# A change to a kernel

A Trainium2 kernel in raw Bass. Each change is traced through the code before it is run; then its result is given, and at the end why.

## The inputs

From the reference program:

~~~python
kernel_name = 'mk_xattn_ffn_d2_seqx_r4_43a457'
~~~

The reference program's inputs, by name, type and shape:

~~~text
x: float32 [16, 256, 256]
ctx_1024: float32 [16, 256, 256]
L0_xattn_igate_w: float32 [8, 768]
L0_xattn_igate_b: float32 [8]
L0_xattn_fgate_w: float32 [8, 768]
L0_xattn_fgate_b: float32 [8]
L0_xattn_ln_scale: float32 [256]
L0_ffn_gate_w: float32 [16, 256]
L0_ffn_Wg: float32 [16, 512, 256]
L0_ffn_Wu: float32 [16, 512, 256]
L0_ffn_Wd: float32 [16, 256, 512]
L0_ffn_Ws_g: float32 [512, 256]
L0_ffn_Ws_u: float32 [512, 256]
L0_ffn_Ws_d: float32 [256, 512]
L1_ffn_Wg: float32 [256, 8]
L1_ffn_bg: float32 [8]
L1_ffn_W1: float32 [8, 256, 1024]
L1_ffn_b1: float32 [8, 1024]
L1_ffn_W2: float32 [8, 1024, 256]
L1_ffn_b2: float32 [8, 256]
L1_ffn_gamma: float32 [256]
L1_ffn_beta: float32 [256]
~~~

## The kernel

This version passes the check below. Parts that the changes do not touch are left out, as marked.

~~~python
import numpy as np
import concourse.bass as bass
from concourse import mybir
from contextlib import ExitStack
FP = mybir.dt.float32
BF = mybir.dt.bfloat16
U32 = mybir.dt.uint32
I32 = mybir.dt.int32
FR = mybir.dt.float32r
ALU = mybir.AluOpType
ACT = mybir.ActivationFunctionType
AX = mybir.AxisListType
B, S, D, NH = 16, 256, 256, 8
N = B * S
E0, F0, CAP = 16, 512, 32
E1, H1 = 8, 1024
NT = N // 128
TS = 256
TILES = (2 * N + E1 * (TS - 1)) // TS
# ... lines 20 to 26 stand in the diff
    def up(self, *key, by=1):
        self.n += by
        self.at[key] = self.n
        return self.sem, by
    def of(self, *key):
        if not self.end:
            return self.sem, 1
        return self.sem, self.at[key]
    def all(self):
        return self.sem, self.end or 1
class Bank:
    def __init__(self, t):
        self.t, self.until = t, None
    def take(self, sig, *key):
        was, self.until = self.until, (sig, key)
        return was[0].of(*was[1]) if was else None
class Turns:
    def __init__(self, banks):
        self.banks, self.i, self.got = banks, -1, {}
    def take(self, use, sig, *key):
# ... lines 47 to 49 left out
        return bank.t, bank.take(sig, *key)
    def of(self, *use):
        return self.got.get(use, self.banks[0].t)
# ... lines 53 to 59 left out
def build(nc, A, out):
    ctx = ExitStack()
    with ctx:
        sigs = []
        def sig(name):
            s = Sig(ctx.enter_context(nc.semaphore(name)))
            sigs.append(s)
            return s
        def ring(name, n):
            return [sig(f"{name}{i}") for i in range(n)]
# ... lines 70 to 72 left out
        dH = dram("dH", [N, D])
        dACC = dram("dACC", [N, D])
        dZ = dram("dZ", [N + TS, D])
        dSL = dram("dSL", [SLROWS, 16])
        dOUT = dram("dOUT", [N + TS, D])
# ... lines 78 to 81 left out
        def in_turn(bs):
            turns.append(Turns(bs))
# ... lines 84 to 87 left out
            def sb(self, name, shape, dt=FP):
                return self.st.enter_context(nc.sbuf_tensor(name, shape, dt))
            def ring(self, name, n, shape, dt=FP):
                return [self.sb(f"{name}{i}", shape, dt) for i in range(n)]
        def rows(b):
            return slice(256 * b, 256 * b + 256)
        def by_chunk(t):
            return t.rearrange("(c p) d -> p c d", p=128)
        def to_all(a, n):
            return a.rearrange("(a n) -> a n", a=1).to_broadcast([128, n])
# ... lines 98 to 107 left out
        const_g = sig("const_pool")
# ... lines 109 to 116 left out
        pint = M1.sb("pint", [128, 2], I32)
# ... lines 118 to 155 left out
        gw_ld, small_ld, ws_ld, rw_ld = sig("gate_w_loaded"), sig("small_loaded"), sig("shared_w_loaded"), sig("router_w_loaded")
# ... lines 157 to 160 left out
        nM_st = sig("max_stored")
# ... lines 162 to 164 left out
        pe_prep, pe_att = sig("pe_prep"), sig("pe_attend")
        pe_tail, pe_ffn = sig("pe_tail"), sig("pe_shared")
        v_w, a_w = sig("dve_weights"), sig("act_weights")
        v_prep, v_att, v_tail = sig("dve_prep"), sig("dve_attend"), sig("dve_tail")
        v_ffn, v_rt = sig("dve_shared"), sig("dve_route")
        a_prep, a_att, a_tail = sig("act_prep"), sig("act_attend"), sig("act_tail")
        a_ffn, a_rt = sig("act_shared"), sig("act_route")
        g_prep, g_att, g_tail, g_ffn = sig("pool_prep"), sig("pool_attend"), sig("pool_tail"), sig("pool_shared")
# ... lines 173 to 184 left out
        def pe_stage1(pe):
# ... lines 186 to 196 left out
            def gates(g):
                bank, was = misc.take(("gate", g), v_prep, "rows", g)
# ... lines 199 to 280 left out
            def up(p, f, m):
                if p or f:
                    pe.wait_ge(*(a_ffn.of("gelu", *prev(p, f)) if m == 0 else v_ffn.of("gf", *prev(p, f))))
                if f == 0 and m == 0:
                    pe.wait_ge(*v_tail.of(2 * p + 1, "Hl"))
                    if p == 0:
                        pe.wait_ge(*v_w.of("ws", 2))
                n = 0
                for w, x in ((wsh, Hh), (wsh, Hl), (wsl, Hh)):
                    for k in range(2):
                        ins = pe.matmul(banks[4 + m].t[:, :], w[:, m, 512 * k + 128 * f:512 * k + 128 * f + 128],
                                        x[p % 2][:, k, :], start=n == 0, stop=n == 5)
                        n += 1
                ins.then_inc(*pe_ffn.up("up", p, f, m))
# ... lines 295 to 402 left out
        def dve_stage1(v):
# ... lines 404 to 416 left out
            def norm_q(b):
                s = qsm[b % 2]
                v.wait_ge(*g_prep.of("r", b))
                for c in range(2):
                    ins = v.tensor_scalar(xp[b % 4][:, c, :], xp[b % 4][:, c, :], s[:, c, 6:7], s[:, c, 8:9], ALU.subtract, ALU.mult)
                ins.then_inc(*v_prep.up("q", b))
            def forget_1(g):
                v.wait_ge(*pe_prep.of("gate", g))
                if g == 0:
                    v.wait_ge(*small_ld.all())
                bank = misc.of("gate", g)
                v.tensor_scalar(r_z[:, :], bank[:, 256:512], gb[:, 1:2], None, ALU.add).then_inc(*v_prep.up("z0", g))
                v.tensor_scalar(r_ig[:, :], bank[:, 0:256], gb[:, 0:1], None, ALU.add).then_inc(*v_prep.up("rows", g))
                v.wait_ge(*v_prep.of("z0", g))
                v.scalar_tensor_tensor(out=r_e[:, :], in0=r_z[:, :], scalar=-1.0, in1=r_z[:, :],
                                       op0=ALU.mult, op1=ALU.min).then_inc(*v_prep.up("e", g))
            def forget_2(g):
# ... lines 434 to 437 left out
                v.tensor_tensor_scan(r_cs[:, :], ones[:, 0:256], r_z[:, :], 0.0, ALU.mult, ALU.add).then_inc(*v_prep.up("cs", g))
# ... lines 439 to 443 left out
                v.tensor_scalar(r_nM[:, :], r_M[:, :], -1.0, None, ALU.mult).then_inc(*v_prep.up("nM", g))
                v.tensor_tensor(r_t[:, :], r_cs[:, :], r_M[:, :], ALU.add).then_inc(*v_prep.up("t", g))
            def weigh_scores(b, c):
# ... lines 447 to 449 left out
                for k in range(2):
                    s0 = 256 * c + 128 * k
                    d = Dm[b % 2][:, c, 4 * k:4 * k + 4, :]
                    v.tensor_tensor(d, quad[:, :, s0:s0 + 128], d, ALU.mult).then_inc(*v_att.up("C", b, c, k))
            def mask_state(b):
                v.wait_ge(*pe_att.of("KV", b))
                v.tensor_tensor(KV[b % 2][:, :, :, :], quad[:, 2, 0:264].rearrange("p (k h d) -> p k h d", k=2, h=4),
                                hm4[:, :].unsqueeze(1).unsqueeze(3).to_broadcast([128, 2, 4, 33]), ALU.mult).then_inc(*v_att.up("KV", b))
            def add_state(b):
                v.wait_ge(*pe_att.of("qKV", b))
                o = Oo[b % 2][:, 1, :, :]
                v.tensor_tensor(o, quad[:, 3, 0:264].rearrange("p (h d) -> p h d", h=8),
                                cols[b // 4 % 2][:, 5, heads(b)].unsqueeze(2).to_broadcast([128, 8, 33]), ALU.mult).then_inc(*v_att.up("O", b))
# ... lines 463 to 465 left out
            def tail_heads(b):
# ... lines 467 to 469 left out
                v.scalar_tensor_tensor(out=n_[:, 0, :, :], in0=o[:, :, :, 32], scalar=-1.0, in1=o[:, :, :, 32],
                                       op0=ALU.mult, op1=ALU.max).then_inc(*v_tail.up(b, "abs"))
# ... lines 472 to 477 left out
                v.tensor_tensor(h1[b % 2][:, :, :].rearrange("p c (h d) -> p (c h) d", h=8),
                                o[:, :, :, :].rearrange("p c h d -> p (c h) d")[:, :, 0:32],
                                n_[:, 0, :, :].rearrange("p c h -> p (c h)").unsqueeze(2).to_broadcast([128, 16, 32]),
                                ALU.mult).then_inc(*v_tail.up(b, "h"))
# ... lines 482 to 492 left out
                for c in range(2):
                    ins = v.scalar_tensor_tensor(out=h1[b % 2][:, c, :], in0=h1[b % 2][:, c, :], scalar=s[:, 0, c, 6:7],
                                                 in1=lns[:, :], op0=ALU.subtract, op1=ALU.mult)
                ins.then_inc(*v_tail.up(b, "hw"))
            def tail_residual(b):
# ... lines 498 to 501 left out
                for c in range(2):
                    ins = v.scalar_tensor_tensor(out=x1[b % 6][:, c, :], in0=h1[b % 2][:, c, :], scalar=s[:, 0, c, 8:9],
                                                 in1=xr[b % 2][:, c, :], op0=ALU.mult, op1=ALU.add)
# ... lines 505 to 513 left out
            def tail_norm(b):
# ... lines 515 to 519 left out
                for c in range(2):
                    ins = v.tensor_scalar(Ht[b % 2][:, c, :], x1[b % 6][:, c, :], s[:, 1, c, 6:7], s[:, 1, c, 8:9], ALU.subtract, ALU.mult)
# ... lines 522 to 527 left out
            def gate_up(p, f):
# ... lines 529 to 532 left out
                v.tensor_tensor(gf[:, :], gs[f % 2][:, :], banks[5].t[:, :], ALU.mult).then_inc(*v_ffn.up("gf", p, f))
            def add_down(p, tt):
                sum_down(v, p, tt)
            def route_max(r):
# ... lines 537 to 542 left out
                v.tensor_tensor(l3, l3, sm1[:, :].unsqueeze(2).to_broadcast([128, 16, E0]), ALU.subtract).then_inc(*v_rt.up("sub", r))
            def route_prob(r):
# ... lines 545 to 550 left out
                v.tensor_tensor(l3, l3, sm1[:, :].unsqueeze(2).to_broadcast([128, 16, E0]), ALU.mult).then_inc(*v_rt.up("prob", r))
            def route_pick(r, rounds=range(4)):
# ... lines 553 to 558 left out
                v.tensor_scalar(bof[:, :], pint[:, 1:2], float(2048 * r), None, ALU.add)
# ... lines 560 to 583 left out
            def gate_weights():
                v.wait_ge(*gw_ld.all())
# ... lines 586 to 588 left out
            def other_weights():
                v.wait_ge(*rw_ld.all())
# ... lines 591 to 693 left out
        def act_stage1(a):
# ... lines 695 to 778 left out
            for s in STEPS1:
# ... lines 780 to 819 left out
                else:
# ... lines 821 to 832 left out
                    if s == -3:
                        for m in range(3):
                            a.wait_ge(*ws_ld.all())
# ... lines 836 to 848 left out
        def pool_stage1(g):
# ... lines 850 to 854 left out
            g.iota(pint[:, 0:1], [[0, 1]], base=0, channel_multiplier=1).then_inc(*const_g.up("pint"))
# ... lines 856 to 859 left out
            g.affine_select(out=ident[:, :], in_=ident[:, :], compare_op=ALU.not_equal, fill=1.0,
                            base=0, pattern=[[-1, 128]], channel_multiplier=1).then_inc(*const_g.up("id"))
            g.affine_select(out=hm4[:, :], in_=ones[:, 0:4], compare_op=ALU.is_ge, fill=0.0,
                            base=0, pattern=[[-32, 4]], channel_multiplier=1).then_inc(*const_g.up("hm0"))
            g.affine_select(out=tri[:, :], in_=ones[:, 0:128], compare_op=ALU.is_ge, fill=0.0,
                            base=0, pattern=[[1, 128]], channel_multiplier=-1).then_inc(*const_g.up("tri"))
            g.wait_ge(*const_g.of("hm0"))
            g.affine_select(out=hm4[:, :], in_=hm4[:, :], compare_op=ALU.is_ge, fill=0.0,
                            base=31, pattern=[[32, 4]], channel_multiplier=-1)
            g.affine_select(out=stri[:, :], in_=ones[:, 0:128], compare_op=ALU.is_gt, fill=0.0,
                            base=0, pattern=[[1, 128]], channel_multiplier=-1).then_inc(*const_g.up("stri"))
            def rsqrt(s, sig_, what, b):
                g.tensor_scalar(s[:, :, 9:10], s[:, :, 7:8], EPS, None, ALU.add).then_inc(*sig_.up(what + "+", b))
                g.wait_ge(*sig_.of(what + "+", b))
                g.tensor_tensor(s[:, :, 8:9], s[:, :, 9:10], mhalf[:, :].unsqueeze(1).to_broadcast([128, 2, 1]),
# ... lines 875 to 878 left out
            def weigh_v(b):
# ... lines 880 to 883 left out
                g.tensor_tensor(wV[b % 2][:, :, :], V[b % 2][:, 0, :, :],
                                cols[b // 4 % 2][:, 4, heads(b)].unsqueeze(2).to_broadcast([128, 8, 33]), ALU.mult).then_inc(*g_att.up("wV", b))
            def causal(b, c):
# ... lines 887 to 889 left out
                g.affine_select(out=m, in_=m, compare_op=ALU.is_ge, fill=-1e30, base=0,
                                pattern=[[0, NH], [1, 128]], channel_multiplier=-1).then_inc(*g_att.up("M", b, c))
# ... lines 892 to 932 left out
        def sp_stage1(sp):
            def x_in(b):
                if b >= 4:
                    sp.wait_ge(*pe_prep.of("q", b - 4))
                sp.dma_start(xp[b % 4][:, :, :], by_chunk(A["x"][rows(b), :])).then_inc(*xp_ld[b % 4].up(b, by=16))
            def ctxT_in(b):
                if b >= 8:
                    sp.wait_ge(*pe_att.of("S", b - 8))
                sp.dma_start(cT[b % 8][:, :, :], A["ctxT"][:, rows(b)].rearrange("(k p) t -> p k t", p=128)
                             ).then_inc(*cT_ld[b % 8].up(b, by=16))
            def ctx_in(b):
                if b >= 2:
                    sp.wait_ge(*pe_att.of("KV", b - 2))
                sp.dma_start(cb[b % 2][:, :, :], by_chunk(A["ctx"][rows(b), :])).then_inc(*cb_ld[b % 2].up(b, by=16))
            def residual_in(b):
                if b >= 2:
                    sp.wait_ge(*v_tail.of(b - 2, "x1"))
                sp.dma_start(xr[b % 2][:, :, :], by_chunk(A["x"][rows(b), :])).then_inc(*xr_ld[b % 2].up(b, by=16))
# ... lines 951 to 961 left out
            def h_out(b):
                sp.wait_ge(*v_tail.of(b, "Ht"))
                sp.dma_start(by_chunk(dH[rows(b), :]), Ht[b % 2][:, :, :]).then_inc(*H_st[b % 2].up(b, by=16))
# ... lines 965 to 1017 left out
            for s in (*acc_st, *H_st):
                sp.wait_ge(*s.all())
        M1.st.close()
        M3 = Mem()
        W1 = M3.sb("W1", [128, E1, 2, H1])
        M2 = Mem()
        wraw = [M2.ring(f"wraw{m}", (2, 2, 1)[m], [128, 1024]) for m in range(3)]
        ewh = [M2.ring(f"ewh{m}", 2, [128, 1024], FR) for m in range(3)]
        ewl = [M2.ring(f"ewl{m}", 2, [128, 1024], FR) for m in range(3)]
        xe = M2.ring("xe", 2, [128, 4, D])
        xeh = M2.ring("xeh", 2, [128, 2, 512], FR)
        xel = M2.ring("xel", 2, [128, 2, 512], FR)
        eg = M2.ring("eg", 2, [128, 512])
        egf = M2.ring("egf", 2, [128, 512])
# ... lines 1032 to 1037 stand in the diff
        w1_ld = sig("w1_loaded")
        pe_ex, v_ex, a_ex = sig("pe_expert"), sig("dve_expert"), sig("act_expert")
        tb_ex = in_turn(banks[4:6])
        yb_ex = in_turn(banks[6:8])
        g0_ld = ring("first_x_gathered", 4)
        BPS = ((0,), (1,), (2, 3), ())
# ... lines 1044 to 1052 left out
            def up(x, f, m):
                bank = banks[2 * m + f % 2]
                was = bank.take(*((a_ex, "gelu", x, f) if m == 0 else (v_ex, "gf", x, f)))
                if was:
                    pe.wait_ge(*was)
                if f == 0:
                    pe.wait_ge(*v_ex.of("w", x, m))
                if f == 0 and m == 0:
                    pe.wait_ge(*v_ex.of("xl", x, 3))
                n = 0
                for a_, b_ in ((ewh, xeh), (ewl, xeh), (ewh, xel)):
                    for k in range(2):
                        ins = pe.matmul(bank.t[:, :], a_[m][x % 2][:, 512 * k + 128 * f:512 * k + 128 * f + 128],
                                        b_[x % 2][:, k, :], start=n == 0, stop=n == 5)
                        n += 1
                ins.then_inc(*pe_ex.up("up", x, f, m))
# ... lines 1069 to 1094 left out
        def dve_stage2(v):
# ... lines 1096 to 1104 left out
            def gate_up(x, f):
                v.wait_ge(*a_ex.of("gelu", x, f))
                v.wait_ge(*pe_ex.of("up", x, f, 1))
                v.tensor_tensor(egf[f % 2][:, :], eg[f % 2][:, :], banks[2 + f % 2].t[:, :], ALU.mult).then_inc(*v_ex.up("gf", x, f))
# ... lines 1109 to 1117 left out
            for x in range(E0):
                for f in range(4):
                    gate_up(x, f)
                    h_low(x, f)
                    if x + 1 < E0:
                        for bp in BPS[f]:
                            x_low(x + 1, bp)
                        if f < 2:
# ... lines 1126 to 1131 stand in the diff
                a.wait_ge(*ew_ld[m][x % len(wraw[m])].of(x))
                if x >= 2:
                    a.wait_ge(*pe_ex.of(*(("up", x - 2, 3, m) if m < 2 else ("dn", x - 2, 3))))
                a.copy(ewh[m][x % 2][:, :], raw[:, :]).then_inc(*a_ex.up("w", x, m))
            def x_high(x, bp):
                a.wait_ge(*pe_ex.of("x", x, bp))
# ... lines 1138 to 1175 left out
        def pool_stage2(g):
# ... lines 1177 to 1188 left out
                                     in_=ye[x % 2][:, tt, :], in_offset=None, compute_op=ALU.add).then_inc(*sc_st[tt].up(x, by=16))
            g.wait_ge(*v_rt.of("idx", 1))
            for s in H_st:
                g.wait_ge(*s.all())
            gather(0)
            gather(1)
# ... lines 1195 to 1200 stand in the diff
        def expert_w_in(sp, x, m):
            ring_ = len(wraw[m])
            if x >= ring_:
                sp.wait_ge(*v_ex.of("w", x - ring_, m))
            sp.dma_start(wraw[m][x % ring_][:, :].rearrange("p (k f) -> p k f", k=4 if m == 2 else 2),
                         A[("Wg", "Wu", "Wd")[m]][x].rearrange("(k p) f -> p k f", p=128)
                         ).then_inc(*ew_ld[m][x % ring_].up(x, by=16))
        def sp_stage2(sp):
            def w_load(x, m):
                expert_w_in(sp, x, m)
            w_load(1, 2)
            for x in range(E0):
# ... lines 1213 to 1218 stand in the diff
                    w_load(x + 2, 2)
        M2.st.close()
        FULL, PARTS = 2 * N // TS, E1 - 1
        VISITS = FULL + PARTS
# ... lines 1223 to 1230 stand in the diff
        gam = M6.sb("gam", [128, D])
        bet = M6.sb("bet", [128, D])
        M4 = Mem()
        before = M4.sb("before", [128, NT + 1, 8])
        rt3 = M4.ring("rt3", 2, [128, 5, 4, 8])
        c3T = M4.ring("c3T", 2, [128, 2, 512])
        mask3 = M4.sb("mask3", [128, 3, 128])
# ... lines 1238 to 1245 stand in the diff
        ti = M4.sb("ti", [128, FULL], I32)
        t256 = M4.sb("t256", [128, FULL])
        S3 = M4.ring("S3", 4, [128, 3, 128])
        x2 = M4.ring("x2", 4, [128, 4, D])
        z3 = M4.ring("z3", 3, [128, 4, D])
        Q3 = M4.ring("Q3", 2, [128, 4, D])
        zT = M4.ring("zT", 2, [128, 2, 512])
        xsm = M4.ring("xsm", 2, [128, 4, 16])
        zsm = M4.ring("zsm", 2, [128, 4, 16])
        en = M4.ring("en", 3, [128, 4, 2, 16])
        lg3 = M4.ring("lg3", 2, [128, 4, 8])
        v8 = M4.sb("v8", [128, 4, 8])
        i8 = M4.sb("i8", [128, 4, 8], U32)
        po = M4.ring("po", 3, [128, 4, 2], U32)
        cn = M4.sb("cn", [128, 6, 8])
        lo, hi, ov, key, own, val = (Q3[n // 4][:, n % 4, :].rearrange("p (t x) -> p t x", x=8) for n in range(6))
        code = M4.sb("code", [128, VISITS])
        codi = M4.sb("codi", [128, VISITS], I32)
# ... lines 1264 to 1270 stand in the diff
        z_st = ring("z_stored", 3)
        sx_st = ring("slots_written", 3)
        pe_l1, v_l1, a_l1, g_l1 = sig("pe_linear"), sig("dve_linear"), sig("act_linear"), sig("pool_linear")
        v_r3, c3_g = sig("dve_top2"), sig("pool_tables")
        sb3, qb3, tb3 = in_turn(banks[0:2]), in_turn(banks[2:4]), in_turn(banks[4:6])
        PAIRS = B // 2
        STEPS = range(PAIRS + 3)
        def at(j):
            return j if 0 <= j < PAIRS else None
# ... lines 1280 to 1283 left out
        def pe_stage3(pe):
# ... lines 1285 to 1317 left out
            def logits(j):
# ... lines 1319 to 1321 left out
                if j == 0:
                    pe.wait_ge(*r3_ld.all())
# ... lines 1324 to 1328 left out
            def places(j):
                was = banks[7].take(v_r3, j, "place")
                if was:
                    pe.wait_ge(*was)
                pe.wait_ge(*v_r3.of(j, "sums3"))
                pe.matmul(banks[7].t[:, 0:32], stri[:, :], rt3[j % 2][:, 3, :, :], start=True, stop=False)
                pe.matmul(banks[7].t[:, 0:32], ones[:, 0:128], before[:, 4 * j:4 * j + 4, :], start=False, stop=True).then_inc(*pe_l1.up("r", j))
# ... lines 1336 to 1346 stand in the diff
                if at(i + 1) is not None:
                    own_scores(2 * i + 2)
                    own_scores(2 * i + 3)
                if at(i - 2) is not None:
                    logits(i - 2)
            was = banks[6].take(v_r3, "cnt")
            pe.wait_ge(*was)
            pe.matmul(banks[6].t[:, 0:8], ones[:, 0:128], before[:, NT, :], start=True, stop=True).then_inc(*pe_l1.up("n"))
# ... lines 1355 to 1370 stand in the diff
                    v.wait_ge(*pe_l1.of("Q", b - 4))
                v.tensor_tensor(S3[b % 4][:, :, :], sb3.of(b)[:, 0:384].rearrange("p (m s) -> p m s", m=3),
                                mask3[:, :, :], ALU.mult).then_inc(*v_l1.up("S", b))
            def stats(s, t, to, j):
                for c in range(4):
# ... lines 1376 to 1383 left out
            def shift(s, to, j):
# ... lines 1385 to 1387 left out
                v.scalar_tensor_tensor(out=s[:, :, 10:11], in0=s[:, :, 6:7], scalar=-1.0, in1=s[:, :, 8:9],
                                       op0=ALU.mult, op1=ALU.mult).then_inc(*v_l1.up(to + "b", j))
# ... lines 1390 to 1405 left out
            def add_bias(j):
                v.wait_ge(*pe_l1.of("l", j))
                v.tensor_tensor(lg3[j % 2][:, :, :], banks[6].t[:, 0:32].rearrange("p (c x) -> p c x", c=4),
                                bgr[:, :].unsqueeze(1).to_broadcast([128, 4, 8]), ALU.add).then_inc(*v_l1.up("l", j))
# ... lines 1410 to 1412 left out
            def pick(p):
# ... lines 1414 to 1427 left out
                for k in range(2):
                    ins = v.tensor_tensor(oh[:, k, :, :], i8f[:, :, k:k + 1].to_broadcast([128, 4, 8]),
                                          io8f[:, :].unsqueeze(1).to_broadcast([128, 4, 8]), ALU.is_equal)
# ... lines 1431 to 1437 left out
            def slots(p):
                i8f, oh, prd, slot = fields(p)
                v.wait_ge(*a_l1.of("he", p))
                v.tensor_scalar(i8f[:, :, 4:5], i8f[:, :, 3:4], 1.0, None, ALU.add).then_inc(*v_r3.up(p, "1+"))
                v.wait_ge(*pe_l1.of("r", p))
                v.scalar_tensor_tensor(out=slot, in0=io8f[:, :].unsqueeze(1).to_broadcast([128, 4, 8]), scalar=float(REG),
                                       in1=banks[7].t[:, 0:32].rearrange("p (c x) -> p c x", c=4),
                                       op0=ALU.mult, op1=ALU.add).then_inc(*v_r3.up(p, "place"))
                if p >= 3:
                    v.wait_ge(*sx_st[p % 3].of(p - 3))
                v.tensor_copy(en[p % 3][:, :, :, 1].bitcast(I32), tok[:, 4 * p:4 * p + 4].unsqueeze(2).to_broadcast([128, 4, 2]))
                v.wait_ge(*v_r3.of(p, "1+"))
                v.reciprocal(en[p % 3][:, :, 0, 0:1], i8f[:, :, 4:5]).then_inc(*v_r3.up(p, "w0"))
                v.wait_ge(*v_r3.of(p, "place"))
                v.tensor_tensor(oh[:, :, :, :], oh[:, :, :, :], slot.unsqueeze(1).to_broadcast([128, 2, 4, 8]),
                                ALU.mult).then_inc(*v_r3.up(p, "ohp"))
                v.wait_ge(*v_r3.of(p, "w0"))
                v.tensor_tensor(en[p % 3][:, :, 1, 0:1], i8f[:, :, 3:4], en[p % 3][:, :, 0, 0:1], ALU.mult)
                v.wait_ge(*v_r3.of(p, "ohp"))
                for k in range(2):
                    ins = v.tensor_reduce(i8f[:, :, 6 + k], oh[:, k, :, :], AX.X, ALU.add)
                ins.then_inc(*v_r3.up(p, "sum"))
                v.wait_ge(*v_r3.of(p, "sum"))
                v.tensor_copy(po[p % 3][:, :, :], i8f[:, :, 6:8]).then_inc(*v_r3.up(p, "po"))
            mask_scores(0)
            mask_scores(1)
# ... lines 1464 to 1480 stand in the diff
                    mask_scores(2 * i + 2)
                    mask_scores(2 * i + 3)
                if at(i - 2) is not None:
                    if i == 2:
                        v.wait_ge(*r3_ld.all())
# ... lines 1486 to 1488 left out
            v.tensor_copy(cn[:, 2, :], banks[6].t[:, 0:8]).then_inc(*v_r3.up("cnt"))
            v.wait_ge(*v_r3.of("cnt"))
            def per_row(t):
                return t[:, :].unsqueeze(2).to_broadcast([128, FULL, 8])
            def per_expert(k):
                return cn[:, k, :].unsqueeze(1).to_broadcast([128, FULL, 8])
            v.tensor_tensor_scan(cn[:, 1, :], ones[:, 0:8], cn[:, 2, :], 0.0, ALU.mult, ALU.add).then_inc(*v_r3.up("ends"))
            v.wait_ge(*v_r3.of("ends"))
            v.tensor_tensor(cn[:, 3, :], cn[:, 1, :], cn[:, 2, :], ALU.subtract).then_inc(*v_r3.up("bases"))
            v.scalar_tensor_tensor(out=hi[:, :, :], in0=per_row(t256), scalar=float(TS), in1=per_expert(1), op0=ALU.add, op1=ALU.min).then_inc(*v_r3.up("hi"))
            v.wait_ge(*v_r3.of("bases"))
            v.tensor_tensor(lo[:, :, :], per_row(t256), per_expert(3), ALU.max).then_inc(*v_r3.up("lo"))
            v.tensor_tensor(val[:, :, :], per_row(t256), per_expert(3), ALU.subtract).then_inc(*v_r3.up("from"))
# ... lines 1502 to 1505 left out
            v.scalar_tensor_tensor(out=key[:, :, :], in0=ov[:, :, :], scalar=8.0, in1=per_expert(4), op0=ALU.mult, op1=ALU.add).then_inc(*v_r3.up("key"))
# ... lines 1507 to 1514 left out
            v.tensor_tensor(hi[:, :, :], own[:, :, :], lo[:, :, :], ALU.mult).then_inc(*v_r3.up("own rows"))
            v.wait_ge(*v_r3.of("own rows"))
            v.tensor_reduce(code[:, 0:FULL], hi[:, :, :], AX.X, ALU.add).then_inc(*v_r3.up("full code"))
            def decode(cols, what):
# ... lines 1519 to 1522 left out
                v.tensor_scalar(te[:, 1, cols], codi[:, cols], 65535, None, ALU.bitwise_and).then_inc(*v_r3.up(what + " tiles"))
            decode(slice(0, FULL), "full")
            v.tensor_scalar(key[:, :, :], val[:, :, :], float(TS // 2), 0.0, ALU.add, ALU.min).then_inc(*v_r3.up("back"))
# ... lines 1526 to 1530 left out
            v.tensor_tensor_scan(lo[:, :, :].rearrange("p t x -> p (t x)"), ones[:, :], flat, 0.0, ALU.mult, ALU.add).then_inc(*v_r3.up("rank"))
            v.wait_ge(*v_r3.of("begin"))
            v.scalar_tensor_tensor(out=val[:, :, :], in0=val[:, :, :], scalar=-float(E1 * REG), in1=per_expert(5),
                                   op0=ALU.add, op1=ALU.add).then_inc(*v_r3.up("part row"))
            v.wait_ge(*v_r3.of("part row"))
            v.tensor_tensor(val[:, :, :], val[:, :, :], own[:, :, :], ALU.mult).then_inc(*v_r3.up("part rows"))
            v.wait_ge(*v_r3.of("part rows"))
            v.wait_ge(*v_r3.of("rank"))
            for j in range(PARTS):
                ins = v.scalar_tensor_tensor(out=picked[j // 4][:, j % 4, :], in0=lo[:, :, :].rearrange("p t x -> p (t x)"), scalar=float(j + 1),
                                             in1=val[:, :, :].rearrange("p t x -> p (t x)"), op0=ALU.is_equal, op1=ALU.mult)
            ins.then_inc(*v_r3.up("picked"))
            v.wait_ge(*v_r3.of("picked"))
            v.tensor_reduce(code[:, FULL:FULL + 4], picked[0][:, :, :], AX.X, ALU.add)
            v.tensor_reduce(code[:, FULL + 4:VISITS], picked[1][:, 0:PARTS - 4, :], AX.X, ALU.add).then_inc(*v_r3.up("summed"))
            v.wait_ge(*v_r3.of("summed"))
            v.tensor_scalar(code[:, FULL:VISITS], code[:, FULL:VISITS], float(E1 * REG), None, ALU.add).then_inc(*v_r3.up("part code"))
            decode(slice(FULL, VISITS), "part")
        def act_stage3(a):
            a.dma_start(w1r[:, :, :], A["L1g"].rearrange("(k p) e -> p k e", p=128)).then_inc(*r3_ld.up("w", by=16))
# ... lines 1551 to 1560 stand in the diff
                    ins = a.activation(dst[:, c, :], src[:, c, :], ACT.Identity, scale=s[:, c, 8:9], bias=s[:, c, 10:11])
                ins.then_inc(*a_l1.up(key, j))
            def z_copy(b):
                j, t0 = b // 2, 256 * (b % 2)
                a.wait_ge(*pe_l1.of("T", b))
                if j >= 2 and b % 2 == 0:
# ... lines 1567 to 1584 left out
            for i in STEPS:
                if at(i - 2) is not None:
                    z_copy(2 * i - 4)
                    z_copy(2 * i - 3)
                if at(i + 1) is not None:
                    queries(i + 1)
                if at(i - 1) is not None:
                    j = i - 1
                    if j >= 3:
                        a.wait_ge(*z_st[j % 3].of(j - 3))
                    normed(z3[j % 3], x2[j % 4], zsm[j % 2], "z", "z", j)
                if at(i - 2) is not None:
# ... lines 1597 to 1604 stand in the diff
            g.iota(tok[:, :], [[128, NT]], base=0, channel_multiplier=1)
            g.iota(ti[:, :], [[1, FULL]], base=0, channel_multiplier=0).then_inc(*c3_g.up("iota"))
            def rsqrt(s, to, j):
                g.wait_ge(*v_l1.of(to + "v", j))
                g.tensor_tensor(s[:, :, 8:9], s[:, :, 9:10], mhalf[:, :].unsqueeze(1).to_broadcast([128, 4, 1]), ALU.pow).then_inc(*g_l1.up(to, j))
# ... lines 1610 to 1615 stand in the diff
                    g.indirect_dma_start(out=dSL[:, :], out_offset=bass.IndirectOffsetOnAxis(ap=po[p % 3][:, c, k:k + 1], axis=0),
# ... lines 1617 to 1634 stand in the diff
                    sp.wait_ge(*pe_l1.of("S", 2 * j - 3))
                sp.dma_start(c3T[j % 2][:, :, :], A["ctxT"][:, pair_rows(j)].rearrange("(k p) t -> p k t", p=128)).then_inc(*ct_ld[j % 2].up(j, by=16))
            def x_in(j):
                if j >= 4:
# ... lines 1639 to 1645 stand in the diff
            ctxT_in(1)
            for s in sc_st:
                sp.wait_ge(*s.all())
            for j in range(4):
                x_in(j)
            for i in STEPS:
                if at(i - 1) is not None:
                    j = i - 1
                    sp.wait_ge(*v_l1.of("x3", 2 * j + 1))
                    sp.dma_start(by_chunk(out[pair_rows(j), :]), x2[j % 4][:, :, :]).then_inc(*x3_st[j % 4].up(j, by=16))
                if at(i + 2) is not None:
                    ctxT_in(i + 2)
                if at(i - 1) is not None:
                    sp.wait_ge(*a_l1.of("z", j))
                    for d_ in (dZ, dOUT):
                        sp.dma_start(by_chunk(d_[pair_rows(j), :]), z3[j % 3][:, :, :]).then_inc(*z_st[j % 3].up(j, by=16))
                if i >= 1 and at(i + 3) is not None:
                    x_in(i + 3)
                for x in W2_AT.get(i, ()):
                    sp.dma_start(W2[:, x, :, :], A["W2"][x].rearrange("(k p) f -> p k f", p=128)).then_inc(*w2_ld.up(x, by=16))
            for s in (*x3_st, *z_st):
                sp.wait_ge(*s.all())
        M4.st.close()
# ... lines 1669 to 1675 left out
        xh = M7.ring("xh", 2, [128, 2, TS], FR)
        xl = M7.ring("xl", 2, [128, 2, TS], FR)
        gl = M7.ring("gl", 3, [128, 2, TS])
        hh = M7.ring("hh", 2, [128, 4, TS], FR)
        hl = M7.ring("hl", 2, [128, 4, TS], FR)
# ... lines 1681 to 1686 left out
        sy_st = sig("tile_y_added")
        pe_t, v_t, a_t = sig("pe_tile"), sig("dve_tile"), sig("act_tile")
        ab4 = in_turn(banks[1:4])
        UNITS = []
        for i in range(VISITS):
            UNITS.append((i, 1, 0))
            if i:
                UNITS.append((i - 1, 2, 1))
            UNITS += [(i, 1, 1), (i, 2, 0)]
        UNITS.append((VISITS - 1, 2, 1))
# ... lines 1697 to 1699 left out
        def width(i):
            return TS if ORDER[i] < FULL else TS // 2
        def blocks(i):
            return range(width(i) // 128)
        def pe_stage4(pe):
# ... lines 1705 to 1714 left out
            def up(i, half):
                n = UNIT[i, 1, half]
                vh, vl = (t[n % 3][:, :].rearrange("p (k f) -> p k f", k=2) for t in (wh, wl))
                for q_ in range(2):
                    bank, was = ab4.take((i, half, q_), a_t, "gelu", i, half, q_)
                    if was:
                        pe.wait_ge(*was)
                    if q_ == 0:
                        pe.wait_ge(*v_t.of("w", n))
                        if half == 0:
                            pe.wait_ge(*v_t.of("xl", i))
                    for c in range(2):
                        fs = slice(128 * (2 * q_ + c), 128 * (2 * q_ + c) + 128)
                        m = 0
                        for ww, xx in ((vh, xh), (vh, xl), (vl, xh)):
                            for k in range(2):
                                ins = pe.matmul(bank[:, TS * c:TS * c + width(i)], ww[:, k, fs], xx[i % 2][:, k, 0:width(i)], start=m == 0, stop=m == 5)
                                m += 1
                    ins.then_inc(*pe_t.up("up", i, half, q_))
# ... lines 1734 to 1769 left out
        def dve_stage4(v):
            regs = {}
            def expert(i):
                if i not in regs:
                    regs[i] = v.value_load(te[0:1, 0, ORDER[i]:ORDER[i] + 1], min_val=0, max_val=E1 - 1)
# ... lines 1775 to 1795 left out
            for n, (i, kind, half) in enumerate(UNITS):
# ... lines 1797 to 1806 left out
                elif half == 1:
# ... lines 1808 to 1815 left out
                    v.tensor_scalar(y1[i % 2][:, tt, :], y1[i % 2][:, tt, :], es[i % 6][:, tt, 0:1], None, ALU.mult).then_inc(*v_t.up("yw", i))
        def act_stage4(a):
            regs = {}
            def expert(i):
                if i not in regs:
                    regs[i] = a.value_load(te[0:1, 0, ORDER[i]:ORDER[i] + 1], min_val=0, max_val=E1 - 1)
                    regs.pop(i - 2, None)
                return regs[i]
            def w_high(n):
                i, kind, half = UNITS[n]
                if (kind, half) != (2, 1):
                    if n == 2:
                        a.wait_ge(*w2_ld.all())
# ... lines 1829 to 1836 left out
            for s in (w1_ld, *x3_st, *z_st):
                a.wait_ge(*s.all())
# ... lines 1839 to 1842 left out
            for n, (i, kind, half) in enumerate(UNITS):
                if n + 2 < len(UNITS):
                    w_high(n + 2)
                if kind == 1:
                    for q_ in range(2):
# ... lines 1848 to 1855 left out
                        for c in range(2):
                            cc = 4 * half + 2 * q_ + c
                            ins = a.activation(g_[:, c, 0:width(i)], ab4.of(i, half, q_)[:, TS * c:TS * c + width(i)], ACT.Gelu, bias=b1c[i % 6][:, cc:cc + 1])
# ... lines 1859 to 1865 left out
                elif half == 1 and width(i) == TS:
                    a.wait_ge(*v_t.of("y", i, 0))
                    a.activation(y1[i % 2][:, 0, :], y1[i % 2][:, 0, :], ACT.Copy, scale=es[i % 6][:, 0, 0:1]).then_inc(*a_t.up("yw", i))
        def pool_stage4(g):
# ... lines 1870 to 1879 left out
            for i in range(VISITS):
                if i + 3 < VISITS:
                    gather(i + 3)
                if i == 4:
                    g.wait_ge(*ln_ld.all())
                if 0 <= i - 4 < B:
                    g.dma_start(by_chunk(out[rows(i - 4), :]), bet[:, :].unsqueeze(1).to_broadcast([128, 2, D]), accum_op=ALU.add
# ... lines 1887 to 1893 left out
            g.wait_ge(*sy_st.all())
            g.wait_ge(*beta_st.all())
        def sp_stage4(sp):
            def entries(i):
                if i >= 6:
                    sp.wait_ge(*sy_st.of(i - 6))
                r = sp.value_load(te[0:1, 1, ORDER[i]:ORDER[i] + 1], min_val=0, max_val=E1 * REG)
                sp.dma_start(es[i % 6][:, 0:len(blocks(i)), :], dSL[bass.ds(r, width(i)), 0:2].rearrange("(c p) d -> p c d", p=128)).then_inc(*es_ld[i % 6].up(i, by=16))
            def biases(i):
                r = sp.value_load(te[0:1, 0, ORDER[i]:ORDER[i] + 1], min_val=0, max_val=E1 - 1)
# ... lines 1904 to 1908 left out
                sp.dma_start(b2c[i % 4][:, :], A["b2"][bass.ds(r, 1), :].to_broadcast([128, D])).then_inc(*b2_ld[i % 4].up(i, by=16))
            for s in sx_st:
                sp.wait_ge(*s.all())
# ... lines 1912 to 1922 left out
        fsm = M8.ring("fsm", PAIRS, [128, 4, 16])
        zc = M8.ring("zc", PAIRS, [128, 4, D])
        nc_ = M8.ring("nc", 4, [128, 4, D])
        xc = M8.ring("xc", 3, [128, 4, D])
        ADDED = 2 * (PAIRS - 3)
        fz_ld, fx_ld = ring("moe_loaded", B), ring("x3_loaded", 3)
        out_ad, out_st = ring("out_added", 8), sig("out_stored")
        v_f, a_f, g_f = sig("dve_final"), sig("act_final"), sig("pool_final")
        def dve_stage5(v):
# ... lines 1932 to 1944 left out
            def shift(j):
                s = fsm[j]
                v.wait_ge(*g_f.of("r", j))
                v.scalar_tensor_tensor(out=s[:, :, 10:11], in0=s[:, :, 6:7], scalar=-1.0, in1=s[:, :, 8:9],
                                       op0=ALU.mult, op1=ALU.mult).then_inc(*v_f.up("b", j))
            def scale(b):
                n = nc_[b // 2 % 4][:, chunks(b), :]
                v.wait_ge(*a_f.of("n", b))
                v.tensor_tensor(n, n, gam[:, :].unsqueeze(1).to_broadcast([128, 2, D]), ALU.mult).then_inc(*v_f.up("g", b))
                if b >= ADDED:
                    v.wait_ge(*v_f.of("g", b))
                    v.wait_ge(*fx_ld[(b - ADDED) // 2].all())
                    v.tensor_tensor(n, n, xc[(b - ADDED) // 2][:, chunks(b), :], ALU.add).then_inc(*v_f.up("y", b))
            for j in range(PAIRS + 1):
                if j < PAIRS:
                    stats(j)
                if j == 1:
                    v.wait_ge(*ln_ld.all())
                if j:
                    scale(2 * j - 2)
                if j < PAIRS:
# ... lines 1966 to 1968 left out
        def act_stage5(a):
            for j in range(PAIRS):
# ... lines 1971 to 1979 left out
        def pool_stage5(g):
            def add(b):
                g.wait_ge(*v_f.of("g", b))
                g.dma_start(by_chunk(out[rows(b), :]), nc_[b // 2 % 4][:, chunks(b), :], accum_op=ALU.add
                            ).then_inc(*out_ad[b % 8].up(b, by=16))
            for j in range(PAIRS):
                s = fsm[j]
                g.wait_ge(*v_f.of("v", j))
                g.tensor_tensor(s[:, :, 8:9], s[:, :, 9:10], mhalf[:, :].unsqueeze(1).to_broadcast([128, 4, 1]), ALU.pow).then_inc(*g_f.up("r", j))
# ... lines 1989 to 1991 left out
        def sp_stage5(sp):
            sp.wait_ge(*sy_st.all())
            for b in range(B):
                sp.dma_start(zc[b // 2][:, chunks(b), :], by_chunk(dOUT[rows(b), :])).then_inc(*fz_ld[b].up(by=16))
            sp.wait_ge(*beta_st.all())
            for b in range(ADDED, B):
                sp.dma_start(xc[(b - ADDED) // 2][:, chunks(b), :], by_chunk(out[rows(b), :])).then_inc(*fx_ld[(b - ADDED) // 2].up(b, by=16))
            for b in range(ADDED, B):
                sp.wait_ge(*v_f.of("y", b))
                sp.dma_start(by_chunk(out[rows(b), :]), nc_[b // 2 % 4][:, chunks(b), :]).then_inc(*out_st.up(b, by=16))
            for s in (*out_ad, out_st):
                sp.wait_ge(*s.all())
# ... lines 2004 to 2035 left out
def kernel(**inputs):
# ... lines 2037 to 2040 left out
    arrays = {
        "x": i["x"].reshape(N, D),
        "ctx": i["ctx_1024"].reshape(N, D),
        "ctxT": t(i["ctx_1024"].reshape(N, D)),
# ... lines 2045 to 2053 left out
        "W1": i["L1_ffn_W1"], "b1": t(i["L1_ffn_b1"].reshape(E1, 8, 128)),
# ... lines 2055 to 2063 left out
    out = nc.dram_tensor("out_0", [N, D], FP, kind="ExternalOutput").ap()
# ... lines 2065 to 2067 left out
~~~

## The check

Each version is built for the chip and then run in the instruction-level simulator with its race detector on. The run must end, and the outputs must be finite and agree with the reference within bounds. A version can fail by a data race, a semaphore race, a deadlock, NaN or inf, wrong values, a read of memory that it has not written, or a refusal by the build. The simulator fills memory that was never written with NaN and refuses most reads of bytes that still belong to an earlier tile.

## Change 1, to the kernel above

~~~diff
--- before.py
+++ after.py
@@ -20,7 +20,7 @@
 EPS = 1e-5
 REG = N + TS
 R32 = float(np.sqrt(32.0))
-SLROWS = (E1 * REG + TS + 2047) // 2048 * 2048
+SLROWS = (E1 * REG + TS + 1023) // 1024 * 1024
 class Sig:
     def __init__(self, sem):
         self.sem, self.n, self.end, self.at = sem, 0, 0, {}
@@ -1032,6 +1032,8 @@
         ehh = M2.ring("ehh", 2, [128, 4, 512], FR)
         ehl = M2.ring("ehl", 2, [128, 4, 512], FR)
         ye = M2.ring("ye", 2, [128, 4, D])
+        sli = M2.sb("sli", [128, 8], I32)
+        slz = M2.sb("slz", [128, 8, 16])
         ew_ld = [ring(f"expert_w{m}_loaded", (2, 2, 1)[m]) for m in range(3)]
         ga_ld = ring("expert_x_gathered", 2)
         sc_st = ring("expert_y_added", 4)
@@ -1126,6 +1128,11 @@
                             w_low(x + 1, f)
                 if x + 1 < E0:
                     w_low(x + 1, 2)
+                if x == 3:
+                    v.wait_ge(*sl_g.of("rows"))
+                    v.tensor_scalar(sli[:, :], sli[:, :], TS - 1, None, ALU.bitwise_and).then_inc(*v_sl.up("in tile"))
+                    v.wait_ge(*v_sl.of("in tile"))
+                    v.tensor_scalar(slz[:, :, 1:2].bitcast(I32), sli[:, :].unsqueeze(2), N, None, ALU.add).then_inc(*v_sl.up("empty"))
         def act_stage2(a):
             def w_high(x, m):
                 raw = wraw[m][x % len(wraw[m])]
@@ -1195,6 +1202,9 @@
             for x in range(E0 + 1):
                 if x + 2 < E0:
                     gather(x + 2)
+                if x == 1:
+                    g.memset(slz[:, :, :], 0.0)
+                    g.iota(sli[:, :], [[1, 8]], base=0, channel_multiplier=8).then_inc(*sl_g.up("rows"))
                 if x:
                     for tt in range(4):
                         scatter(x - 1, tt)
@@ -1213,6 +1223,11 @@
                 for f in range(2):
                     if x + 2 < E0:
                         w_load(x + 2, f)
+                if x == 5:
+                    sp.wait_ge(*v_sl.of("empty"))
+                    sp.dma_start(dSL.rearrange("(k p j) e -> p k (j e)", p=128, j=8),
+                                 slz[:, :, :].rearrange("p j e -> p (j e)").unsqueeze(1).to_broadcast([128, SLROWS // 1024, 128])
+                                 ).then_inc(*init_st.up("slots", by=16))
                 if x % 2 == 0:
                     sp.dma_start(W1[:, x // 2, :, :], A["W1"][x // 2].rearrange("(k p) f -> p k f", p=128)).then_inc(*w1_ld.up(x, by=16))
                 if x + 2 < E0:
@@ -1223,8 +1238,8 @@
         ORDER = []
         for t in range(FULL):
             ORDER.append(t)
-            if t % 4 == 3 and t // 4 < PARTS:
-                ORDER.append(FULL + t // 4)
+            if t % 4 == 3 and t > 3:
+                ORDER.append(FULL + t // 4 - 1)
         M6 = Mem()
         W2 = M6.sb("W2", [128, E1, 8, D])
         te = M6.sb("te", [128, 2, VISITS], I32)
@@ -1238,8 +1253,6 @@
         w1r = M4.sb("w1r", [128, 2, E1])
         bgr = M4.sb("bgr", [128, E1])
         zer = M4.sb("zer", [128, 2, D])
-        sli = M4.sb("sli", [128, 16], I32)
-        slz = M4.sb("slz", [128, 16, 16])
         io8 = M4.sb("io8", [128, 8], I32)
         io8f = M4.sb("io8f", [128, 8])
         tok = M4.sb("tok", [128, NT], I32)
@@ -1264,7 +1277,8 @@
         top = M4.sb("top", [128, FULL])
         picked = [zT[n][:, :, :].rearrange("p k (j t) -> p (k j) t", j=2) for n in range(2)]
         ln_ld, beta_st = sig("final_w_loaded"), sig("beta_added")
-        r3_ld, w2_ld, init_st = sig("top2_w_loaded"), sig("w2_loaded"), sig("slots_cleared")
+        r3_ld, w2_ld, init_st, pad_st = sig("top2_w_loaded"), sig("w2_loaded"), sig("slots_cleared"), sig("pads_cleared")
+        sl_g, v_sl = sig("pool_empty_slots"), sig("dve_empty_slots")
         ct_ld = ring("ctxT_loaded", 2)
         x2_ld = ring("x2_loaded", 4)
         x3_st = ring("x3_stored", 4)
@@ -1336,11 +1350,11 @@
             own_scores(0)
             own_scores(1)
             for i in STEPS:
+                if at(i - 3) is not None:
+                    places(i - 3)
                 if at(i - 1) is not None:
                     attend(2 * i - 2)
                     attend(2 * i - 1)
-                if at(i - 3) is not None:
-                    places(i - 3)
                 if at(i - 2) is not None:
                     z_transposed(2 * i - 4)
                     z_transposed(2 * i - 3)
@@ -1355,16 +1369,6 @@
         def dve_stage3(v):
             for m, t in ((0, tri), (1, ones), (2, tri)):
                 v.tensor_copy(mask3[:, m, :], t[:, 0:128])
-            v.wait_ge(*c3_g.of("iota"))
-            v.tensor_scalar(sli[:, :], sli[:, :], TS - 1, None, ALU.bitwise_and).then_inc(*v_r3.up("sli"))
-            v.wait_ge(*v_r3.of("sli"))
-            v.tensor_scalar(slz[:, :, 1:2].bitcast(I32), sli[:, :].unsqueeze(2), N, None, ALU.add).then_inc(*v_r3.up("slz"))
-            v.tensor_copy(io8f[:, :], io8[:, :])
-            v.tensor_scalar(t256[:, :], ti[:, :], float(TS), None, ALU.mult).then_inc(*v_r3.up("tables"))
-            v.wait_ge(*v_r3.of("tables"))
-            v.tensor_scalar(cn[:, 4, :], io8f[:, :], -1.0, 7.0, ALU.mult, ALU.add)
-            v.tensor_scalar(cn[:, 5, :], io8f[:, :], 65536.0 + REG, None, ALU.mult).then_inc(*v_r3.up("codes"))
-            v.wait_ge(*v_r3.of("codes"))
             def mask_scores(b):
                 v.wait_ge(*pe_l1.of("S", b))
                 if b >= 4:
@@ -1464,17 +1468,24 @@
             x_stats(0)
             v.memset(before[:, 0, :], 0.0)
             shift(xsm[0], "x", 0)
+            v.wait_ge(*c3_g.of("iota"))
+            v.tensor_copy(io8f[:, :], io8[:, :])
+            v.tensor_scalar(t256[:, :], ti[:, :], float(TS), None, ALU.mult).then_inc(*v_r3.up("tables"))
+            v.wait_ge(*v_r3.of("tables"))
+            v.tensor_scalar(cn[:, 4, :], io8f[:, :], -1.0, 7.0, ALU.mult, ALU.add)
+            v.tensor_scalar(cn[:, 5, :], io8f[:, :], 65536.0 + REG, None, ALU.mult).then_inc(*v_r3.up("codes"))
+            v.wait_ge(*v_r3.of("codes"))
             for i in STEPS:
                 if at(i + 1) is not None:
                     x_stats(i + 1)
+                if at(i - 3) is not None:
+                    slots(i - 3)
                 if at(i - 1) is not None:
                     add_attention(2 * i - 2)
                     add_attention(2 * i - 1)
                     z_stats(i - 1)
                 if at(i + 1) is not None:
                     shift(xsm[(i + 1) % 2], "x", i + 1)
-                if at(i - 3) is not None:
-                    slots(i - 3)
                 if at(i - 1) is not None:
                     shift(zsm[(i - 1) % 2], "z", i - 1)
                 if at(i + 1) is not None:
@@ -1551,10 +1562,7 @@
             a.dma_start(bgr[:, :], to_all(A["bg"], E1)).then_inc(*r3_ld.up("b", by=16))
             a.wait_ge(*c3_g.of("zer"))
             for d_ in (dOUT, dZ):
-                a.dma_start(by_chunk(d_[N:N + TS, :]), zer[:, :, :]).then_inc(*init_st.up("zer", by=16))
-            a.wait_ge(*v_r3.of("slz"))
-            a.dma_start(dSL.rearrange("(k p j) e -> p k (j e)", p=128, j=16),
-                        slz[:, :, :].rearrange("p j e -> p (j e)").unsqueeze(1).to_broadcast([128, SLROWS // 2048, 256])).then_inc(*init_st.up("slots", by=16))
+                a.dma_start(by_chunk(d_[N:N + TS, :]), zer[:, :, :]).then_inc(*pad_st.up("zer", by=16))
             def normed(dst, src, s, to, key, j):
                 a.wait_ge(*v_l1.of(to + "b", j))
                 for c in range(4):
@@ -1597,8 +1605,6 @@
                     gap_exp(i - 2)
         def pool_stage3(g):
             g.memset(zer[:, :, :], 0.0).then_inc(*c3_g.up("zer"))
-            g.memset(slz[:, :, :], 0.0)
-            g.iota(sli[:, :], [[1, 16]], base=0, channel_multiplier=16)
             for t in en:
                 g.memset(t[:, :, :, :], 0.0)
             g.iota(io8[:, :], [[1, 8]], base=0, channel_multiplier=0)
@@ -1610,6 +1616,7 @@
             def slots_out(p, c):
                 if p == 0 and c == 0:
                     g.wait_ge(*init_st.all())
+                    g.wait_ge(*pad_st.all())
                 if c == 0:
                     g.wait_ge(*v_r3.of(p, "po"))
                 for k in range(2):
@@ -1617,18 +1624,16 @@
                                          in_=en[p % 3][:, c, k, :], in_offset=None).then_inc(*sx_st[p % 3].up(p, by=16))
             rsqrt(xsm[0], "x", 0)
             for i in STEPS:
-                if at(i - 4) is not None:
-                    slots_out(i - 4, 3)
                 if at(i + 1) is not None:
                     rsqrt(xsm[(i + 1) % 2], "x", i + 1)
+                if at(i - 3) is not None:
+                    slots_out(i - 3, 0)
+                    slots_out(i - 3, 1)
                 if at(i - 1) is not None:
                     rsqrt(zsm[(i - 1) % 2], "z", i - 1)
                 if at(i - 3) is not None:
-                    for c in range(3):
-                        slots_out(i - 3, c)
-            slots_out(PAIRS - 1, 3)
-            for s in sx_st:
-                g.wait_ge(*s.all())
+                    slots_out(i - 3, 2)
+                    slots_out(i - 3, 3)
         def sp_stage3(sp):
             def ctxT_in(j):
                 if j >= 2:
@@ -1639,7 +1644,7 @@
                     sp.wait_ge(*x3_st[j % 4].of(j - 4))
                     sp.wait_ge(*a_l1.of("z", j - 4))
                 sp.dma_start(x2[j % 4][:, :, :], by_chunk(dACC[pair_rows(j), :])).then_inc(*x2_ld[j % 4].up(j, by=16))
-            W2_AT = {0: (0, 1, 2), 1: (3, 4), 2: (5, 6), 3: (7,)}
+            W2_AT = {x: (x,) for x in range(E1)}
             sp.wait_ge(*pe_ex.of("x", E0 - 1, 3))
             sp.wait_ge(*pe_ex.of("up", E0 - 2, 3, 1))
             ctxT_in(0)
~~~

### Trace

**Step 1. The hunks in order.**
- `SLROWS` rounds to 1024, which changes the size of dSL.
- `sli` [128,8] and `slz` [128,8,16] are added to M2.
- DVE stage 2 fills `slz` at x == 3, with waits on `sl_g` and `v_sl`.
- Pool stage 2 does a memset and an iota at x == 1.
- SP stage 2 issues the dSL clear at x == 5 on `init_st`.
- `ORDER` places each partial visit four full tiles later.
- M4 loses `sli` and `slz`. Signals `pad_st`, `sl_g` and `v_sl` are new.
- PE stage 3 runs `places` first in a step.
- DVE stage 3 loses the constants block before `mask_scores`. Part of it returns after `shift(xsm[0], "x", 0)`, and `slots` moves earlier.
- ACT stage 3 keeps only the two zero pads, on `pad_st`.
- Pool stage 3 loses the slot tables, reorders `slots_out`, and drops the final `sx_st` wait.
- `W2_AT` becomes one load per step.

**Step 2. Slot geometry.** N = 4096, TS = 256, REG = 4352, so E1*REG + TS = 35072. The new size is 36095 // 1024 = 35, giving 35840 rows, which is at least 35072. A row is 1024k + 8p + j. The iota gives 8p + j, and `bitwise_and` with 255 gives row mod 256 because 1024 is a multiple of 256. Adding N gives 4096 to 4351, inside dZ's N + TS rows. The destination view is [128, 35, 128] and the broadcast source has that same shape. The values agree.

**Step 3. Space in M2.** Per partition: W1 65536, wraw 20480, ewh 24576, ewl 24576, xe 8192, xeh 8192, xel 8192, eg and egf 8192, ehh 16384, ehl 16384, ye 8192. The sum is 208896. The usable space is about 208 KiB, so about 3,900 remain. The new tiles take 32 + 512 = 544, leaving about 3,400 for permanent tiles. Those visible are ident, tri and stri at 512 each, ones at about 1024, and hm4 and mhalf, near 2.6 KB. The other permanent tiles are left out, so the total cannot be closed; what is visible fits.

**Step 4. New stage 2 chain.** Pool increments `sl_g` "rows" after the memset and iota. DVE waits for it, masks, waits for `v_sl` "in tile", then writes the column and increments "empty". SP waits for "empty" and then issues the DMA. Does a cycle form? Pool's part sits at x == 1 before scatter(0), DVE's at x == 3, SP's at x == 5, so each wait looks backwards. The Pool and DVE operands are all SBUF. The names are bound later in `build`, as `ew_ld` is relative to `sp_stage1`; the stage calls are in left-out lines.

**Step 5. Who waits for the clear?** `slots_out(0, 0)` waits `init_st.all()` and `pad_st.all()` before the first scatter into dSL. SP's clear is therefore ordered with the scatter. The pads are ordered before every later Pool gather.

**Step 6. Dropped `sx_st` wait on Pool.** Who now protects dSL, `en` and `po`? SP stage 4 has `for s in sx_st: sp.wait_ge(*s.all())` before loading entries. The gathered rows, and all that is computed from them, follow from those loads. The exact stage 4 tile above `en` is left out. The visible chain covers xh, xl, gl, hh and hl.

**Step 7. Reordered steps.** Take i = 3. PE `places(0)` waits for "sums3" of pair 0, which DVE makes in `pick(0)`, apparently at step 2. DVE `slots(0)` waits for "he" 0 (ACT step 2) and "r" 0 (PE, start of step 3). Pool then waits for "po" 0 before `rsqrt(zsm)`, while DVE reaches "po" without that rsqrt. At i = 6, `slots(3)` waits `sx_st[0].of(0)`, which Pool issued at step 3. At the last step, i = 10, only pair 7's slots remain. No cycle appears.

**Step 8. The removed DVE block and its waits.** The removed waits are `c3_g` "iota", and `v_r3` "sli", "slz", "tables" and "codes". What did they order besides their own tables? The instructions in front are:
`v.tensor_copy(mask3[:, m, :], t[:, 0:128])`, three times, none with an increment.
Before the change, `v.wait_ge(*v_r3.of("sli"))` stood on a later DVE instruction of the same in-order queue. Meeting it showed the copies finished before any reader.

**Step 9. The first reader now.** After the function definitions comes `mask_scores(0)`. It does `v.wait_ge(*pe_l1.of("S", 0))`, skips the b >= 4 branch, and issues `v.tensor_tensor(S3[0]..., sb3..., mask3[:, :, :], ALU.mult)`. This reads all 384 columns of `mask3`, including mask3[:, 2, :], written by the immediately preceding DVE instruction. Could "S" 0 imply the copies? PE's `own_scores(0)` makes scores from c3T into bank 0. That bank's stage 2 reader is ACT's "gelu", and the copies raise no semaphore that PE could wait on. The moved constants block comes only after `mask_scores(1)` and `shift`. Nothing closes this.

**Step 10. Does the queue order suffice?** The Trainium skill's VectorE page says the drain does not make a same-engine read-after-write safe; an op reading the tail of what the previous op wrote saw stale columns. The kernel's own style agrees, with `v.wait_ge(*v_f.of("g", b))` before rereading `n`. The copies and the multiply are therefore an unordered write and read. If PE is late the values may be right, but the missing edge exists on every schedule.

**Step 11. Remaining places.** `before` is now cleared without the "iota" wait, over ewl's space. It still follows "S" 0, after PE's stage 2 matmuls. The io8f, t256 and cn writes keep their own waits. `ORDER` adds partials at t = 7, 11, ..., 31, indices FULL to FULL + 6, seven in all, so VISITS = 39 is filled. `W2_AT` covers x = 0 to 7 in steps 0 to 7.

**Step 12. Weighing.** The slot geometry, new signals and reordering hold as far as printed. The space total has a small unseen part. The fault present on every schedule is the unfenced DVE read of `mask3` after its copies, so the race detector should report a data race there at the start of stage 3.

Verdict before the run: it fails with a data race (chance of passing: 7 in 100).

### Result

The version failed with a data race.

~~~text
RaceCondition: Single-core race (core 0)
READ(mask3) without proper synchronization with prior op WRITE(mask3) which is DVE instruction #934, but this READ is only synchronized with DVE instructions through #933.
Prior Instruction I-10859 : DVE TensorCopy out=[dt.float32@mask3_set:[[384, 128], [1, 128]]] in=[dt.float32@tri_set:[[128, 128], [1, 128]]] 
Current Instruction I-10863 : DVE TensorTensor wait:S[pe_linear]>=1 out=[dt.float32@S30_set:[[384, 128], [1, 384]]] in=[dt.float32@quad_set:[[2048, 128], [1, 384]], dt.float32@mask3_set:[[384, 128], [1, 384]]] op=AluOpType.mult  update:S[dve_linear]++1
~~~

## Trying a fix

Steps 8 to 10 found this fault. I-10859, DVE instruction #934, is a `mask3` copy from `tri`; I-10863 is the multiply in `mask_scores(0)`, synchronized through #933 and waiting only for `pe_linear`. A completion wait on the copies must return.

~~~diff
--- before.py
+++ after.py
@@ -1369,5 +1369,7 @@
         def dve_stage3(v):
             for m, t in ((0, tri), (1, ones), (2, tri)):
-                v.tensor_copy(mask3[:, m, :], t[:, 0:128])
+                ins = v.tensor_copy(mask3[:, m, :], t[:, 0:128])
+            ins.then_inc(*v_r3.up("mask"))
+            v.wait_ge(*v_r3.of("mask"))
             def mask_scores(b):
                 v.wait_ge(*pe_l1.of("S", b))
~~~

The last copy now raises `v_r3`, and DVE waits for it before `mask_scores(0)`, so all three copies precede the first read. DVE makes the increment itself ahead of the wait, so no cycle forms, and later `v_r3` counts shift together. No tile is added. The remaining risk lies in stages 3 and 4, which the stopped run had not finished: the dropped `sx_st` wait and the left-out tiles over `en` could still show a race. Chance of passing: 83 in 100.

The patched version passed the check.

The run confirms that the data race is gone and that the rest of the change passes with it; the patched version was not run on a chip. The patch cures the fault: the wait demands only the completion that the read needs. The constants block stays where the change put it. The printed lines show no second place to mend.

## Why change 1 failed

A read by DVE of what DVE has just written needs a completion wait or an explicit drain: the Trainium skill's VectorE page says that the per-op DRAIN does not make it safe, and the run shows that queue order is not enough. Before the change, the waits on `v_r3` "sli", "tables" and "codes" gave that proof, since the increments that met them came from DVE instructions issued after the copies.

On a chip the VectorE page measured stale reads of the tail of a tile just written by the preceding DVE op. The last copy directly precedes this multiply apart from a wait, but the multiply reads the 256 columns of `mask3[:, 0:2, :]` before `mask3[:, 2, :]`, so even a wait already satisfied need not leave that block exposed. A late "S" would hide any stale read; not run.

The trace in hindsight. The verdict was right, and steps 8 to 10 decided it. One detail of step 8 is false: no wait on "slz" stood in the DVE block, which only incremented it; that wait was in `act_stage3`, and the verdict does not rest on it. The recounts hold: 35 × 1024 = 35840 rows, 208896 bytes per partition in M3 and M2 together with 544 added, and seven partial visits at t = 7 to 31. Step 3 puts the whole sum under M2, but `W1` is a tile of M3, so M2 alone takes 143360 bytes before the change; the total is unaffected. Step 3's permanent-tile total, step 6's tile above `en`, and step 7's `pick` and "sums3" rested on left-out lines. The patched version's pass settles for the simulator the space, the slot clear, the reordered steps and the dropped `sx_st` wait, since the patch touches none of them.

To carry over. When a block between a DVE write and its DVE reader is moved or removed, list the waits in it: a wait on a later instruction's increment may be the only proof that un-signalled earlier writes finished. A wait on another engine's signal replaces it only if that signal follows from the write.
